# A change to a kernel

A Trainium2 kernel in raw Bass. Each change is traced through the code before it is run; then its result is given, and at the end why.

## The inputs

From the reference program:

~~~python
kernel_name = 'mk_vit_tower_cls_d1_tok_img4096_r4_da1356'
~~~

The reference program's inputs, by name, type and shape:

~~~text
x: float32 [64, 128, 64, 2]
cls_tok: float32 [1, 1, 1024]
L0_tok_log_dt: float32 [128]
L0_tok_B: float32 [128, 64, 2]
L0_tok_inv_A_real: float32 [128, 64]
L0_tok_A_imag: float32 [128, 64]
L0_attn_Lambda_ri: float32 [64, 2]
L0_attn_p_ri: float32 [64, 2]
L0_attn_q_ri: float32 [64, 2]
L0_attn_Vc_ri: float32 [64, 64, 2]
L0_attn_Ct_ri: float32 [1, 64, 2]
L0_attn_Bp: float32 [64, 1]
L0_attn_D: float32 [1]
L0_attn_log_step: float32 [1]
L0_ffn_W_base: float32 [1024, 1024]
L0_ffn_b_base: float32 [1024]
L0_ffn_W_router: float32 [8, 1024]
L0_ffn_b_router: float32 [8]
L0_ffn_lora_A: float32 [8, 1024, 16]
L0_ffn_lora_B: float32 [8, 16, 1024]
~~~

## The kernel

This version passes the check below. Parts that the changes do not touch are left out, as marked.

~~~python
from contextlib import ExitStack
import numpy as np
import concourse.bass as bass
from concourse import mybir
F32 = mybir.dt.float32
F32R = mybir.dt.float32r
I32 = mybir.dt.int32
U16 = mybir.dt.uint16
ALU = mybir.AluOpType
ACT = mybir.ActivationFunctionType
AX = mybir.AxisListType
P = 128
C = 64
H = 128
N = 64
L = 1024
NB = L // P
E = 8
RK = 16
ER = E * RK
AR = ER + E
WA = AR + L
CUTS = (0, 386, 774, WA)
NC = len(CUTS) - 1
TH = P // C
TILES = H // TH
NE, NF = 8, 16
PW = NB + NE + NF
EPS = 1e-5
MAGIC = 12582912.0
MAGIC13 = 1536.0
TWO_PI = float(np.float32(6.2831850))
# ... lines 33 to 41 left out
def shape_tables():
    f = np.float32
    ident = np.eye(P, dtype=f)
    power = np.concatenate([128 * np.arange(NB), 16 * np.arange(NE), np.arange(NF)])
    phase = np.zeros((P, PW))
    phase[0::2, 0:NB + NE] = 0.25
    powers = np.concatenate([np.broadcast_to(power, (P, PW)), phase], 1).astype(f)
    half = np.pi * np.arange(L) / L
    half = np.stack([np.cos(half), np.sin(half)]).astype(f)
# ... lines 51 to 53 left out
    twiddle = np.concatenate([np.cos(ang), -np.sin(ang)], 2) / L
    k = np.arange(1, E + 1)
    mean_of_top = np.tril(np.ones((E, E))) / k[:, None]
    sparse = np.concatenate([mean_of_top.ravel(), -1.0 / k])
    mask = np.triu(np.ones((P, P)))
# ... lines 59 to 65 stand in the diff
        "k_half": np.concatenate([half[0], half[1]], 1),
        "k_small": small.astype(f),
        "k_sparse": sparse.astype(f),
    }
def laid_out(a):
    def paired(m):
        return np.repeat(m, 2, axis=0)
    def halves(m):
        return np.tile(m.reshape(N, -1), (2, 1))
    def rows(v):
# ... lines 76 to 99 left out
def raw(t, offset, dims):
    return bass.AP(tensor=t.tensor, offset=offset, ap=[list(d) for d in dims])
def build(nc, a, out, dbg=None):
    with ExitStack() as ctx:
        def sb(name, shape, dt=F32):
            return ctx.enter_context(nc.sbuf_tensor(name, shape, dt))
# ... lines 106 to 109 left out
        with nc.sbuf_tensor("early", [P, 7, L], F32) as early:
            pass
        g_hi, g_lo = sb("g_hi", [P, TH, NB, C], F32R), sb("g_lo", [P, TH, NB, C], F32R)
        h1_lo = sb("h1_lo", [P, NB, P], F32R)
        h2_hi, h2_lo = sb("h2_hi", [P, 2, NB, P], F32R), sb("h2_lo", [P, 2, NB, P], F32R)
# ... lines 115 to 121 stand in the diff
        t_hi, t_lo = sb("t_hi", [P, L], F32R), sb("t_lo", [P, L], F32R)
        t_sum_hi, t_sum_lo = sb("t_sum_hi", [P, 5 * P], F32R), sb("t_sum_lo", [P, 5 * P], F32R)
        t_first = sb("t_first", [P, P])
        neg_cum = sb("neg_cum", [P, L])
        biases = sb("biases", [P, L + 2 * E + E * E])
        bias, b_router, sparse = biases[:, 0:L], biases[:, L:L + E], biases[:, L + E:]
        planes_t = sb("planes_t", [P, 7, P])
        cls_hi, cls_lo = sb("cls_hi", [P, NB], F32R), sb("cls_lo", [P, NB], F32R)
# ... lines 130 to 137 stand in the diff
        q_a, q_b = sb("q_a", [P, TH, P]), sb("q_b", [P, TH, P])
        q_hi, q_lo = sb("q_hi", [P, TH, P], F32R), sb("q_lo", [P, TH, P], F32R)
        h1_t = sb("h1_t", [P, NB, P])
        h1_hi = sb("h1_hi", [P, NB, P], F32R)
        h1, h2 = sb("h1", [P, L]), sb("h2", [P, L])
# ... lines 143 to 153 left out
        top_sums = sb("top_sums", [P, E, E])
        tau1 = sb("tau1", [P, 1])
# ... lines 156 to 162 stand in the diff
        p_b = psum("p_b", 1024)
        p_f = psum("p_f", NC * 512)
        names = ("ld_first ld_second ld_third ld_half ld_small ld_const ld_clst ld_cls ld_ar ld_lora ld_bias ld_x0 ld_x1 "
# ... lines 166 to 172 stand in the diff
                 "h1T h1_t h1hi h1lo h1cut h1go h1turn h1_sb mvar1 rs1 y_mm u_out u_added h2_s h2cut h2go h2turn h2_t h2hi h2lo mvar2 rs2 h2b "
                 "ar_mm base0 gated hwT hw_split u_done u_hi_s u_split o_mm fin").split()
        S = {n: sem(n) for n in names}
# ... lines 176 to 185 left out
        def pieces(space, widths):
            at, found = 0, []
# ... lines 188 to 191 left out
        LH = L // 2
# ... lines 193 to 209 left out
        ar_raw = ar_flat.rearrange("p (k n) -> p k n", k=NB)
# ... lines 211 to 219 left out
        inv_re, inv_im = h1[:, 0:LH], h2[:, 0:LH]
        t_rev = h2[:, :]
        w_raw = (h2_bias[:, 0, :], h2_bias[:, 1, :], res[:, 0, :], res[:, 1, :]) + tuple(early[:, i, :] for i in (3, 5, 4, 6))
        u = q_b[:, :, :].rearrange("p h b -> p (h b)")
        u_hi, u_lo = t_hi[:, 6 * P:8 * P], t_lo[:, 6 * P:8 * P]
# ... lines 225 to 232 stand in the diff
            return words.bitcast(U16).rearrange("p (l r) -> p r l", r=2)
        def by_head_psum(bank):
            return bank[:, :].rearrange("p (h a c) -> p h a c", h=TH, a=NB)
# ... lines 236 to 242 left out
        def bcast(ap, axis, count):
            shape = list(ap.shape)
            shape.insert(axis, count)
            return ap.unsqueeze(axis).broadcast_to(shape)
# ... lines 247 to 254 left out
        def step_chain(eng, name):
            count = [0]
            def own(ins):
                count[0] += 1
                ins.then_inc(S[name], 1)
            def start():
                count[0] = 0
                eng.sem_clear(S[name])
            own.start, own.wait = start, lambda: eng.wait_ge(S[name], count[0])
            return own
        mul, add, sub = ALU.mult, ALU.add, ALU.subtract
# ... lines 266 to 295 left out
        def _(sp):
            def load(dst, src, s):
                sp.dma_start(dst, src).then_inc(S[s], 16)
# ... lines 299 to 309 left out
            load(ident4[:, :], a["k_ident"], "ld_const")
            load(ar_flat, a["low_rank"], "ld_ar")
# ... lines 312 to 318 stand in the diff
                load(x_in[:, t % 2, :], x_tiles[:, t - 1, :], f"ld_x{t % 2}")
            load(lora_b, a["lora_b"], "ld_lora")
            for i in range(6, 8):
                load_w(i)
            load(biases[:, 0:L + E + E * E + E], raw(a["biases"], 0, [[0, P], [1, L + E + E * E + E]]), "ld_bias")
            sp.wait_ge(S["s4_sum"], 1)
            load(h1[:, :], raw(a["cls"], 0, [[0, P], [1, L]]), "ld_cls")
            sp.wait_ge(S["s4_ktc"], 1)
            sp.dma_start(raw(kpad, P, [[P, NB], [1, P]]), k_rows).then_inc(S["k_out"], 16)
            sp.wait_ge(S["k_out"], 32)
            sp.dma_start(t_rev, raw(kpad, 1, [[1, P], [1, L]])).then_inc(S["k_back"], 16)
            def load_x(t, par):
                load(x_in[:, par, :], x_tiles[:, bass.ds(t - 1, 1), :].rearrange("p t f -> p (t f)"), f"ld_x{par}")
            def store(t, par):
                for k in range(TH):
                    dst = out[:, bass.ds(TH * t + k - 1, 1), :].rearrange("c a l -> c (a l)")
                    sp.dma_start(dst, res[k * C:(k + 1) * C, par, :]).then_inc(S[f"stored{par}"], 16)
            def turn_h1(t):
                sp.wait_ge(S["h1cut"], t)
                sp.sem_inc(S["h1go"], 1)
                sp.dma_start_transpose(h1_turned[:, :, :], h1_halves[:, :, :].rearrange("p r l -> p (r l)"))\
                    .then_inc(S["h1turn"], 16)
            def turn_h2(t):
                sp.wait_ge(S["h2cut"], t)
                sp.sem_inc(S["h2go"], 1)
                sp.dma_start_transpose(h2_turned[:, :, :], h2_halves).then_inc(S["h2turn"], 16)
            sp.wait_ge(S["x_ps"], 1)
            load_x(3, 1)
            sp.wait_ge(S["x_ps"], 2)
            load_x(4, 0)
            turn_h1(1)
            sp.wait_ge(S["x_ps"], 3)
# ... lines 351 to 355 left out
            def turn(t, par, more):
                if more:
                    sp.wait_ge(S["x_ps"], t + 3)
# ... lines 359 to 363 left out
                sp.wait_ge(S["fin"], NC * t + NC)
# ... lines 365 to 370 left out
            sp.wait_ge(S["stored0"], 16 + 32 * (TILES // 2))
            sp.wait_ge(S["stored1"], 32 * (TILES // 2))
# ... lines 373 to 376 left out
        def sum_of_kernel(pe):
            for bank in range(2):
                cols = slice(512 * bank, 512 * bank + 512)
                last = pe.matmul(p_b[:, cols], ones[:, :], cum_blocks[:, cols], start=True, stop=True)
            last.then_inc(S["cum_mm"], 1)
        def sums_of_blocks(pe):
            for cols in (slice(0, 4 * P), slice(4 * P, 5 * P)):
                pe.matmul(p_b[:, cols], exch, t_rev[:, P + cols.start:P + cols.stop], start=True, stop=False)
                last = pe.matmul(p_b[:, cols], exch, t_rev[:, 3 * P + cols.start:3 * P + cols.stop], start=False, stop=True)
            last.then_inc(S["t_sum_s"], 1)
        def triangle(pe, bank, start, stop):
            hi = 4 * bank + 4
            for j in range(4 * bank, hi - 1):
                three(pe, p_a[:, j * P:hi * P], h1_hi[:, j, :], h1_lo[:, j, :], t_hi[:, 0:(hi - j) * P], t_lo[:, 0:(hi - j) * P],
                      start and j == 4 * bank, False)
            return pe.matmul(p_a[:, (hi - 1) * P:hi * P], h1_t[:, hi - 1, :], t_first[:, :], start=False, stop=stop)
# ... lines 393 to 400 stand in the diff
                pe.wait_ge(S["w_cent"], i + 1)
                if i in W_BEFORE:
                    pe.wait_ge(S["w_hi_s"], W_BEFORE[i] + 1)
                    pe.wait_ge(S["w_lo_s"], W_BEFORE[i] + 1)
                for k in range(NB):
                    last = pe.transpose(w_turned[i][:, k * P:(k + 1) * P], w_raw[i][:, k * P:(k + 1) * P], ident)
                last.then_inc(S["w_tr"], 1)
            pe.wait_ge(S["ld_const"], 16)
            turn_w(0)
            pe.wait_ge(S["p_chain"], 1)
            pe.wait_ge(S["ld_ar"], 16)
            for k in range(NB):
                last = pe.matmul(p_s[:, 256:256 + AR], ones[:, :], ar_raw[:, k, :], start=(k == 0), stop=(k == NB - 1))
            last.then_inc(S["ar_mean"], 1)
            turn_w(1)
# ... lines 416 to 429 stand in the diff
            pe.matmul(p_s[:, 64:80], dft_cos, at3[:, NB:3 * NB], start=True, stop=False)
            pe.matmul(p_s[:, 64:80], dft_sin, at3[:, 0:2 * NB], start=False, stop=True).then_inc(S["s4_b"], 1)
            pe.wait_ge(S["s4_k"], 1)
            pe.transpose(p_s[0:NB, 128:256], kern, ident).then_inc(S["s4_kt"], 1)
            turn_w(3)
            pe.wait_ge(S["w_hi_s"], 2)
            pe.wait_ge(S["w_lo_s"], 2)
            pe.wait_ge(S["k_back"], 16)
            pe.matmul(p_f[:, 0:512], exch, t_rev[:, 0:512], start=True, stop=True)
            pe.matmul(p_f[:, 512:6 * P], exch, t_rev[:, 512:6 * P], start=True, stop=True).then_inc(S["t_rev"], 1)
            pe.wait_ge(S["cum_blk"], 1)
            pe.wait_ge(S["w_hi_s"], 3)
            pe.wait_ge(S["w_lo_s"], 3)
# ... lines 443 to 446 left out
            pe.wait_ge(S["w_hi_s"], 4)
            pe.wait_ge(S["w_lo_s"], 4)
            def step(t, par, turn):
                n = t if isinstance(t, int) else None
                cur, feed, nxt = n is None or n <= TILES, n is None or n >= 1, n is None or n < TILES
                prv = 1 - par
                if cur:
                    pe.wait_ge(S["h1hi"], t + 1)
                    pe.wait_ge(S["h1lo"], t + 1)
                    if feed:
                        pe.wait_ge(S["h2_s"], 2 * t)
                    if n == 1:
# ... lines 459 to 471 stand in the diff
                    for i in range(2):
                        for x, out_block, at in ((2 + i, 4, 1 - i), (i, 6, 3 - i)):
                            last = three(pe, p_a[:, out_block * P:(out_block + 2) * P], h1_hi[:, x, :], h1_lo[:, x, :],
# ... lines 475 to 488 stand in the diff
                    pe.wait_ge(S["h2lo"], t)
                    feed_forward(t, prv, 0, n)
                if nxt:
# ... lines 492 to 494 left out
                    for h in range(TH):
                        g_of = [g[:, h, :, :].rearrange("p a c -> p (a c)") for g in (g_hi, g_lo)]
# ... lines 497 to 507 stand in the diff
                    pe.wait_ge(S["hw_split"], 2 * t)
                    if n == 1:
                        pe.wait_ge(S["lb_done"], 1)
                    for c in range(NC):
                        bank, w = product(c)
                        at = c * 512 + (AR if c == 0 else 0)
# ... lines 514 to 518 left out
            def feed_forward(t, prv, c, n):
                if n is None or n >= 2:
                    pe.wait_ge(S["fin"], NC * (t - 2) + c + 1)
                bank, w = product(c)
                for k in range(NB):
# ... lines 524 to 528 left out
                    last = three(pe, p_f[:, bank], h2_hi[:, prv, k, :], h2_lo[:, prv, k, :], wa_hi[:, k, w], wa_lo[:, k, w],
                                 k == 0, c == 0 and k == NB - 1)
                if c == 0:
                    last.then_inc(S["ar_mm"], 1)
            steps(pe, step)
        @block.scalar
        def _(act):
            def mean_w(i):
# ... lines 537 to 539 left out
                act.activation(neg_cum[:, :], w_raw[i], ACT.Copy, scale=-1.0 / L, accum_out=w_mean[:, i:i + 1]).then_inc(S["w_mean"], 1)
# ... lines 541 to 543 left out
            def high_w(i):
# ... lines 545 to 555 stand in the diff
            act.wait_ge(S["ld_clst"], 16)
            act.activation(cls_hi[:, :], cls_columns, ACT.Copy).then_inc(S["cls_s"], 1)
            act.activation(h1_t[:, :, :], bcast(cls_columns, 2, P), ACT.Copy).then_inc(S["h1_t"], 1)
            act.wait_ge(S["cls_s"], 2)
            act.activation(h1_hi[:, :, :], bcast(cls_hi[:, :].bitcast(F32), 2, P), ACT.Copy).then_inc(S["h1hi"], 1)
            act.activation(h1_lo[:, :, :], bcast(cls_lo[:, :].bitcast(F32), 2, P), ACT.Copy).then_inc(S["h1lo"], 1)
# ... lines 562 to 564 left out
            act.wait_ge(S["s4_re"], 1)
            act.activation(s4_cos, inv_re, ACT.Square).then_inc(S["s4_sq"], 1)
            act.wait_ge(S["s4_d"], 1)
            act.activation(s4_sin, inv_im, ACT.Square).then_inc(S["s4_sq"], 1)
# ... lines 569 to 571 left out
            act.activation(sin_om, phase, ACT.Sin).then_inc(S["ssm_s"], 1)
            act.activation(sin_half, phase, ACT.Sin, scale=0.5).then_inc(S["ssm_s"], 1)
# ... lines 574 to 577 left out
            act.activation(size_flat[:, 0:FIRST_HEADS * PW], size_flat[:, 0:FIRST_HEADS * PW], ACT.Exp).then_inc(S["size_done"], 1)
# ... lines 579 to 588 left out
            act.wait_ge(S["p_chain"], 3)
            act.activation(gate[:, 0:1], minus_half[:, :], ACT.Sin)
            def high_q(t):
                act.wait_ge(S["q_done"], t)
                act.activation(q_hi[:, :, :], q_a[:, :, :], ACT.Copy).then_inc(S["q_hi_s"], 1)
            def x_to_psum(t, par, turn):
                act.wait_ge(S[f"ld_x{par}"], 16 * (turn + 1))
                act.activation(x_psum, x_in[:, par, :], ACT.Copy).then_inc(S["x_ps"], 1)
            def high_g(t):
                act.wait_ge(S["g_done"], t)
                act.activation(flat(g_hi), flat(g_a), ACT.Copy).then_inc(S["g_hi_s"], 1)
            def high_h1(t):
                act.wait_ge(S["h1_t"], t + 1)
                act.activation(h1_hi[:, :, :], h1_t[:, :, :], ACT.Copy).then_inc(S["h1hi"], 1)
            def take_h1(t, bank):
                act.wait_ge(S["h1T"], t)
                act.activation(by_head(h1_t), by_head_psum(bank), ACT.Copy).then_inc(S["h1_t"], 1)
                high_h1(t)
            def part_h1(t):
                act.activation(h1_halves[:, :, :], halves_of(flat_t(h1_t)), ACT.Copy).then_inc(S["h1cut"], 1)
            act.wait_ge(S["cum_in"], 1)
            for r in range(NB):
                last = act.activation(cum_blocks[:, r * P:(r + 1) * P], mask, ACT.Identity, scale=kern[:, r:r + 1],
                                      bias=prefix[:, r:r + 1])
            last.then_inc(S["cum_blk"], 1)
            high_w(3)
# ... lines 615 to 655 stand in the diff
                if cur and feed:
                    act.wait_ge(S["h2_s"], 2 * t + 2)
                    act.wait_ge(S["h2lo"], t)
                    act.activation(h2_halves.rearrange("p (r l) -> p r l", r=2), halves_of(h2[:, :]), ACT.Copy).then_inc(S["h2cut"], 1)
# ... lines 660 to 684 stand in the diff
                if cur and feed:
                    act.wait_ge(S["h2turn"], 16 * t)
                    act.activation(halves_of(flat_t(h2_t)), h2_turned[:, :, :].rearrange("p (r k) c -> p r (k c)", r=2), ACT.Copy)\
                        .then_inc(S["h2_t"], 1)
                    act.wait_ge(S["h2_t"], t + 1)
                    act.activation(h2_hi[:, par, :, :], h2_t[:, :, :], ACT.Copy).then_inc(S["h2hi"], 1)
                if more:
                    high_q(t + 2)
            steps(act, step)
# ... lines 694 to 700 stand in the diff
            def make_u(t):
                if not (isinstance(t, int) and (t == 0 or t >= TILES)):
                    pool.wait_ge(S["q_done"], t + 1)
                pool.wait_ge(S["h1_t"], t + 1)
                pool.tensor_tensor(u.rearrange("p (k c) -> p k c", k=2), h1_t[:, 2:4, :], h1_t[:, 0:2, :], ALU.subtract)\
                    .then_inc(S["u_done"], 1)
            def low_u(t):
                pool.wait_ge(S["u_hi_s"], t + 1)
                pool.tensor_tensor(u_lo, u, u_hi.bitcast(F32), ALU.subtract).then_inc(S["u_split"], 1)
            pool.wait_ge(S["cls_s"], 1)
            pool.tensor_tensor(cls_lo[:, :], cls_columns, cls_hi[:, :].bitcast(F32), ALU.subtract).then_inc(S["cls_s"], 1)
# ... lines 712 to 731 left out
            tt(turns_l, tmp, turns_h, sub)
            pool.sem_inc(S["turns"], 1)
            low_u(0)
            pool.wait_ge(S["ld_third"], 32)
# ... lines 736 to 749 stand in the diff
                    own(pool.tensor_tensor(uw_prod[:, k, :, :, :], power[:, par, :, :, 0:NB],
                                           bcast(planes_t[:, f:f + 2, heads(t)], 3, NB), ALU.mult))
                own.wait()
                last = pool.tensor_tensor(uw[:, par, :, :, :], uw_prod[:, :, 0, :, :], uw_prod[:, :, 1, :, :], ALU.add)
                last.then_inc(S["power_done"], 1)
            def make_q(t, par):
                if isinstance(t, int) and t == 1:
                    pool.wait_ge(S["u_split"], 1)
                else:
                    pool.wait_ge(S["u_split"], t - 1)
                z16 = [power[:, par, k, :, NB:NB + NE] for k in range(2)]
                z1_sin, z1_cos = (power[:, par, k, :, NB + NE:PW] for k in range(2))
                for q, x, y in ((q_a, z16[0], z1_cos), (q_b, z16[1], z1_sin)):
                    own(pool.tensor_tensor(q[:, :, :].rearrange("p h (i j) -> p h i j", i=NE), bcast(x, 3, NF), bcast(y, 2, NE), ALU.mult))
                own.wait()
                pool.tensor_tensor(q_a[:, :, :], q_a[:, :, :], q_b[:, :, :], ALU.add).then_inc(S["q_done"], 1)
# ... lines 766 to 768 left out
            def low_q(t):
                pool.wait_ge(S["q_hi_s"], t)
                if not (isinstance(t, int) and t == 1):
                    pool.wait_ge(S["h1T"], t - 1)
                pool.tensor_tensor(q_lo[:, :, :], q_a[:, :, :], q_hi[:, :, :].bitcast(F32), ALU.subtract).then_inc(S["q_split"], 1)
            def low_g(t):
                pool.wait_ge(S["g_hi_s"], t)
                pool.tensor_tensor(flat(g_lo), flat(g_a), flat(g_hi).bitcast(F32), ALU.subtract).then_inc(S["g_split"], 1)
            def low_h2(t, par):
                pool.wait_ge(S["h2hi"], t + 1)
                if isinstance(t, int) and t < 2:
                    pool.wait_ge(S["w_tr"], 6 + 2 * t)
                pool.tensor_tensor(h2_lo[:, par, :, :], h2_t[:, :, :], h2_hi[:, par, :, :].bitcast(F32), ALU.subtract)\
                    .then_inc(S["h2lo"], 1)
            def make_rstd2(t, par):
                pool.wait_ge(S["mvar2"], t + 1)
                own(pool.tensor_tensor(v_eps[:, 1:2], mv2[:, 1:2], eps[:, :], ALU.add))
                own.wait()
                pool.tensor_tensor(rstd2[:, par, :], v_eps[:, 1:2], minus_half[:, :], ALU.pow).then_inc(S["rs2"], 1)
            def step(t, par, turn):
                n = t if isinstance(t, int) else None
                cur, feed, nxt = n is None or n <= TILES, n is None or n >= 1, n is None or n < TILES
                more = n is None or n < TILES - 1
# ... lines 792 to 794 left out
                if cur:
# ... lines 796 to 798 left out
                    own(pool.tensor_tensor(v_eps[:, 0:1], mv1[:, 1:2], eps[:, :], ALU.add))
                    own.wait()
                    pool.tensor_tensor(rstd1[:, :], v_eps[:, 0:1], minus_half[:, :], ALU.pow).then_inc(S["rs1"], 1)
# ... lines 802 to 811 stand in the diff
                    pool.wait_ge(S["h2_s"], 2 * t + 2)
                    if n is None or n >= 2:
                        pool.wait_ge(S["fin"], NC * (t - 1))
                    pool.tensor_tensor(h2_bias[:, par, :], h2[:, :], bias, ALU.add).then_inc(S["h2b"], 1)
                    if n != 0:
# ... lines 817 to 838 stand in the diff
            ts(one_cos, sin_half, 1.0, None, add)
# ... lines 840 to 855 left out
            tt(planes_t[:, 3, :], tmp, tmp2, add)
            ts(planes_t[:, 6, :], planes_t[:, 3, :], sign)
            tt(tmp, ei, across, mul)
            tt(tmp2, er, along, mul)
# ... lines 860 to 870 stand in the diff
            pool.wait_ge(S["ld_bias"], 16)
            steps(pool, step)
        @block.vector
        def _(dve):
# ... lines 875 to 886 left out
            dve.scalar_tensor_tensor(out=inv_im, in0=s4_cos, scalar=lam[:, 1:2], in1=inv_im, op0=mul, op1=sub).then_inc(S["s4_re"], 1)
            dve.wait_ge(S["s4_re"], 1)
            dve.sem_inc(S["s4_d"], 1)
# ... lines 890 to 901 left out
            dve.wait_ge(S["s4_sq"], 2)
# ... lines 903 to 906 left out
            dve.sem_inc(S["s4_v"], 1)
# ... lines 908 to 942 left out
            dve.sem_inc(S["s4_at"], 1)
            exp_poly(r, p, range(0, 4))
            dve.wait_ge(S["s4_b"], 1)
# ... lines 946 to 949 left out
            dve.sem_inc(S["s4_k"], 1)
            tt(prod[:, 0:NB * NB].rearrange("p (r q) -> p r q", r=NB), earlier.rearrange("p (r q) -> p r q", r=NB), bcast(kern, 1, NB), mul)
            dve.tensor_reduce(prefix, prod[:, 0:NB * NB].rearrange("p (r q) -> p r q", r=NB), AX.X, add).then_inc(S["cum_in"], 1)
            dve.wait_ge(S["s4_kt"], 1)
            dve.tensor_copy(k_rows, p_s[0:NB, 128:256]).then_inc(S["s4_ktc"], 1)
# ... lines 955 to 959 left out
            def low_w(i):
                dve.wait_ge(S["w_hi_s"], i + 1)
                cols = slice(AR + i * P, AR + (i + 1) * P)
                dve.tensor_tensor(wa_lo[:, :, cols], w_turned[i].rearrange("p (k o) -> p k o", k=NB),
                                  wa_hi[:, :, cols].bitcast(F32), sub).then_inc(S["w_lo_s"], 1)
            own = step_chain(dve, "v_step")
# ... lines 966 to 985 stand in the diff
                own(ins)
            def aggregate(s, mv, name):
                own.wait()
                dve.bn_aggr(mv[:, :], st[:, s, :, :].rearrange("p a b -> p (a b)")).then_inc(S[name], 1)
            def products(t, par):
                if not (isinstance(t, int) and t == 1):
                    dve.wait_ge(S["g_split"], t - 1)
                dve.wait_ge(S["x_ps"], t)
                dve.wait_ge(S["power_done"], t)
                for k, g in enumerate((g_a, g_b)):
                    x = x_psum[:, k * TH * C:(k + 1) * TH * C].rearrange("p (h c) -> p h c", h=TH)
                    ins = dve.tensor_tensor(g[:, :, :, :], bcast(x, 2, NB), bcast(uw[:, par, k, :, :], 3, C), mul)
                ins.then_inc(S["g_prod"], 1)
            def gate_step(prv):
# ... lines 1000 to 1009 left out
                dve.tensor_tensor(hw[:, :].rearrange("p (e r) -> p e r", e=E), p_f[:, 0:ER].rearrange("p (e r) -> p e r", e=E),
                                  bcast(gate[:, :], 2, RK), mul).then_inc(S["gated"], 1)
            def finish(prv, c, gated=True):
                at = 512 * c + (AR if c == 0 else 0)
# ... lines 1014 to 1017 left out
            def centre_low_rank():
                dve.wait_ge(S["ar_mean"], 1)
                dve.scalar_tensor_tensor(out=ar_raw, in0=bcast(p_s[:, 256:256 + AR], 1, NB), scalar=-1.0 / L, in1=ar_raw,
                                         op0=mul, op1=add).then_inc(S["ar_cent"], 1)
            def low_h1(t, bank):
                dve.wait_ge(S["h1hi"], t + 1)
                dve.tensor_tensor(by_head(h1_lo), by_head_psum(bank), by_head(h1_hi).bitcast(F32), sub).then_inc(S["h1lo"], 1)
            def step(t, par, turn):
                n = t if isinstance(t, int) else None
                cur, feed, nxt = n is None or n <= TILES, n is None or n >= 1, n is None or n < TILES
                more = n is None or n < TILES - 1
                prv = 1 - par
                own.start()
                def centre(half):
                    cols = slice(512 * half, 512 * half + 512)
                    dve.wait_ge(S["y_mm"], 2 * t + 1 + half)
# ... lines 1034 to 1039 left out
                if cur:
                    if feed:
                        dve.wait_ge(S["h1_sb"], t)
                        stats(h1, 0)
# ... lines 1044 to 1049 stand in the diff
                    own(dve.tensor_tensor(p_a[:, 4 * P:6 * P], p_a[:, 4 * P:6 * P], u_y[:, :], sub))
                    dve.tensor_tensor(p_a[:, 6 * P:8 * P], p_a[:, 6 * P:8 * P], u_y[:, :], add).then_inc(S["u_added"], 1)
# ... lines 1052 to 1056 left out
                    if feed:
                        dve.wait_ge(S["h2b"], t)
                    residual(0)
                    own.wait()
# ... lines 1061 to 1070 stand in the diff
                    stats(h2, 1)
                    aggregate(1, mv2, "mvar2")
                if feed:
# ... lines 1074 to 1076 left out
                    if n is None or n >= 3:
                        dve.wait_ge(S[f"stored{prv}"], 32 * turn - 16 * par)
# ... lines 1079 to 1084 left out
                if n == 1:
                    dve.wait_ge(S["lb_hi_s"], 1)
                    dve.tensor_tensor(lb_lo[:, :], lora_b, lb_hi[:, :].bitcast(F32), sub).then_inc(S["lb_done"], 1)
                if n in (2, 3):
# ... lines 1089 to 1095 stand in the diff
                    dve.tensor_tensor(hw_lo[:, :], hw_psum, hw_hi[:, :].bitcast(F32), sub).then_inc(S["hw_split"], 1)
                if more and n != 0:
                    products(t + 2, par)
                if feed:
# ... lines 1100 to 1102 left out
            own.start()
            low_w(0)
# ... lines 1105 to 1124 stand in the diff
_INS = ["x", "cls_tok", "L0_tok_log_dt", "L0_tok_B", "L0_tok_inv_A_real", "L0_tok_A_imag", "L0_attn_Lambda_ri",
        "L0_attn_p_ri", "L0_attn_q_ri", "L0_attn_Vc_ri", "L0_attn_Ct_ri", "L0_attn_Bp", "L0_attn_D",
# ... lines 1127 to 1141 left out
~~~

## The check

Each version is built for the chip and then run in the instruction-level simulator with its race detector on. The run must end, and the outputs must be finite and agree with the reference within bounds. A version can fail by a data race, a semaphore race, a deadlock, NaN or inf, wrong values, a read of memory that it has not written, or a refusal by the build. The simulator fills memory that was never written with NaN and refuses most reads of bytes that still belong to an earlier tile. The race detector takes semaphore waits and drains, with what follows from them, as order. Queue order serves between TensorE's matmuls and transposes, except in the row-tile case below; on another engine it does not order a compute instruction's write after an earlier compute instruction's read, whatever the distance. It also counts as data races, when nothing orders them, two engines on one PSUM bank and 32-partition quadrant, reads included; two matmuls from different row tiles of one tiling mode into one bank and quadrant; and two Pool instructions in which different Q7 cores both read or both write the same 16 partitions, the cores being counted from each operand's start partition. A wait on an engine's compute instruction covers its earlier compute instructions. Most reads of SBUF or PSUM bytes last written under another tensor's name are refused, padding included.

## Change 1, to the kernel above

~~~diff
--- before.py
+++ after.py
@@ -59,7 +59,7 @@
     sign = np.where(np.arange(P) % 2, -1.0, 1.0)[:, None]
     earlier = np.broadcast_to(np.tril(np.ones((NB, NB)), -1).reshape(1, -1), (P, NB * NB))
     small = np.concatenate([half[0].reshape(P, NB), half[1].reshape(P, NB), twiddle.reshape(P, NB * 2 * NB), sign, mask, earlier], 1)
-    half = np.repeat(half.reshape(2, P, 2, NB // 2).transpose(0, 2, 1, 3).reshape(2, 2, L // 2), N, axis=1)
+    half = np.repeat(half.reshape(2, 2, L // 2), N, axis=1)
     return {
         "k_ident": np.concatenate([ident, ident[::-1], np.cos(ps), np.sin(ps)], 1).astype(f),
         "k_powers": powers,
@@ -115,7 +115,6 @@
         ident4 = sb("ident4", [P, 4 * P])
         ident, exch = ident4[:, 0:P], ident4[:, P:2 * P]
         dft_cos, dft_sin = ident4[:, 2 * P:3 * P], ident4[:, 3 * P:4 * P]
-        ones_r = sb("ones_r", [P, P], F32R)
         ones = sb("ones", [P, P])
         wa_hi, wa_lo = sb("wa_hi", [P, NB, WA], F32R), sb("wa_lo", [P, NB, WA], F32R)
         lb_hi, lb_lo = sb("lb_hi", [P, L], F32R), sb("lb_lo", [P, L], F32R)
@@ -130,8 +129,8 @@
         size = sb("size", [P, H, PW])
         powers = sb("powers", [P, 2 * PW])
         x_in = sb("x_in", [P, 2, 2 * TH * C])
-        turn_f, turn_l, turn_k = (sb(n, [P, TH, PW]) for n in ("turn_f", "turn_l", "turn_k"))
-        angle, wave = sb("angle", [P, 2, TH, PW]), sb("wave", [P, 2, TH, PW])
+        turn_f, turn_l, turn_k = (sb(n, [P, 2 * TH, PW]) for n in ("turn_f", "turn_l", "turn_k"))
+        angle, wave = sb("angle", [P, 2, 2 * TH, PW]), sb("wave", [P, 2, 2 * TH, PW])
         power = sb("power", [P, 2, 2, TH, PW])
         uw_prod, uw = sb("uw_prod", [P, 2, 2, TH, NB]), sb("uw", [P, 2, 2, TH, NB])
         g_a, g_b = sb("g_a", [P, TH, NB, C]), sb("g_b", [P, TH, NB, C])
@@ -156,7 +155,7 @@
         hw = sb("hw", [P, ER])
         hw_hi, hw_lo = sb("hw_hi", [P, P], F32R), sb("hw_lo", [P, P], F32R)
         w_mean = sb("w_mean", [P, NB])
-        zero_row = sb("zero_row", [1, P])
+        zero_row = q_a[0:1, 0, :]
         kpad = nc.dram_tensor("kpad", [1, P + L], F32, kind="Internal").ap()
         p_x = psum("p_x", 512)
         p_a = psum("p_a", 1024)
@@ -166,7 +165,7 @@
                  "ld_w0 ld_w1 ld_w2 ld_w3 ld_w4 ld_w5 ld_w6 ld_w7 k_out k_back stored0 stored1 "
                  "v_chain g_chain p_chain v_step g_step "
                  "exp_done em1_done alpha_s a_sum a_abs turns ssm_r ssm_s planes_done size_e size_done "
-                 "s4_re s4_d s4_sq s4_v s4_half s4_sum s4_at s4_b s4_k s4_kt s4_ktc cum_in cum_mm cum_done "
+                 "s4_re s4_d s4_sq s4_v s4_sum s4_at s4_b s4_k s4_kt s4_ktc cum_in cum_mm cum_done "
                  "t_rev t_hi_s t_first_s t_split t_sum_s t_sum_hi_s t_sum_done lb_hi_s lb_done "
                  "w_mean w_cent cls_s h2_tr cum_blk w_tr w_hi_s w_lo_s ar_mean ar_cent ar_hi_s ar_done size_rest rest_done "
                  "angles waves turn_low power_done x_ps g_prod g_done g_hi_s g_split q_done q_hi_s q_split "
@@ -225,8 +224,8 @@
         cls_columns = top_sums[:, 0, :]
         k_rows = hw[0:NB, :]
         x_tiles = a["x"].rearrange("p t k h c -> p t (k h c)")
-        def heads(t):
-            return bass.ds(TH * (t - 1), TH)
+        def heads(t, tiles=1):
+            return bass.ds(TH * (t - 1), TH * tiles)
         def flat(t):
             return t[:, :, :, :].rearrange("p h a c -> p (h a c)")
         def halves_of(words):
@@ -312,7 +311,7 @@
             for i in range(1, 4):
                 load_w(i)
             sp.wait_ge(S["p_chain"], 2)
-            sp.dma_start(raw(kpad, 0, [[P, 1], [1, P]]), zero_row[:, :]).then_inc(S["k_out"], 16)
+            sp.dma_start(raw(kpad, 0, [[P, 1], [1, P]]), zero_row).then_inc(S["k_out"], 16)
             for i in range(4, 6):
                 load_w(i)
             for t in (1, 2):
@@ -393,8 +392,8 @@
         def product(c):
             return slice(512 * c, 512 * c + CUTS[c + 1] - CUTS[c]), slice(CUTS[c], CUTS[c + 1])
         p_s = p_f[:, 1024:1536]
-        w_turned = tuple({"a": p_a[:, :], "b": p_b[:, :], "f": p_f[:, 0:1024]}[bank] for bank in "afbafffb")
-        W_BEFORE = {3: 0, 5: 4, 6: 5}
+        w_turned = tuple({"a": p_a[:, :], "b": p_b[:, :], "f": p_f[:, 0:1024]}[bank] for bank in "afbaffbf")
+        W_BEFORE = {3: 0, 5: 4, 7: 5}
         @block.tensor
         def _(pe):
             def turn_w(i):
@@ -416,14 +415,11 @@
             pe.wait_ge(S["s4_v"], 1)
             z = z_ends.rearrange("p (j r) -> p j r", r=3)
             for q in range(NB):
-                half, nth = divmod(q, NB // 2)
-                rows = slice(half * N, half * N + N)
-                o = p_s[:, NB * q:NB * q + NB].rearrange("p (j r) -> p j r", r=2)
-                if q == NB // 2:
-                    last.then_inc(S["s4_half"], 1)
-                    pe.wait_ge(S["s4_half"], 1)
-                pe.matmul(o, inv_re[rows, nth::NB // 2], z[rows, :, 1:3], start=True, stop=False)
-                last = pe.matmul(o, inv_im[rows, nth::NB // 2], z[rows, :, 0:2], start=False, stop=True)
+                for half in range(2):
+                    rows = slice(half * N, half * N + N)
+                    o = p_s[rows, NB * q:NB * q + NB].rearrange("p (j r) -> p j r", r=2)
+                    pe.matmul(o, inv_re[rows, q::NB], z[rows, :, 1:3], start=True, stop=False)
+                    last = pe.matmul(o, inv_im[rows, q::NB], z[rows, :, 0:2], start=False, stop=True)
             last.then_inc(S["s4_sum"], 1)
             turn_w(2)
             pe.wait_ge(S["s4_at"], 1)
@@ -459,13 +455,13 @@
                         pe.wait_ge(S["h2_t"], 1)
                     triangle(pe, 0, True, True).then_inc(S["y_mm"], 1)
                     if n == 0:
-                        turn_w(4)
                         pe.wait_ge(S["cum_done"], 1)
                         sums_of_blocks(pe)
                     if n == 1:
                         turn_w(6)
+                    triangle(pe, 1, True, False)
+                    if n == 1:
                         turn_w(7)
-                    triangle(pe, 1, True, False)
                     if n == 0:
                         pe.wait_ge(S["t_sum_hi_s"], 1)
                         pe.wait_ge(S["t_sum_done"], 1)
@@ -475,14 +471,18 @@
                                          t_sum_hi[:, at * P:(at + 2) * P], t_sum_lo[:, at * P:(at + 2) * P],
                                          False, i == 1 and out_block == 6)
                     if n == 1:
-                        pe.wait_ge(S["w_hi_s"], NB)
-                        pe.wait_ge(S["w_lo_s"], NB)
+                        pe.wait_ge(S["w_hi_s"], 7)
+                        pe.wait_ge(S["w_lo_s"], 7)
                     pe.wait_ge(S["u_split"], t + 1)
                     for i in range(2):
                         last = three(pe, u_psum, u_hi[:, i * P:(i + 1) * P], u_lo[:, i * P:(i + 1) * P],
                                      t_hi[:, (4 - i) * P:(6 - i) * P], t_lo[:, (4 - i) * P:(6 - i) * P], i == 0, i == 1)
                     last.then_inc(S["y_mm"], 1)
+                if n == 0:
+                    turn_w(4)
                 if n == 1:
+                    pe.wait_ge(S["w_hi_s"], NB)
+                    pe.wait_ge(S["w_lo_s"], NB)
                     pe.wait_ge(S["ar_done"], 1)
                 if feed:
                     pe.wait_ge(S["h2hi"], t)
@@ -497,11 +497,11 @@
                         last = three(pe, p_b[:, h * 512:(h + 1) * 512], q_hi[:, h, :], q_lo[:, h, :], *g_of, True, True)
                     last.then_inc(S["h1T"], 1)
                 if n == 0:
-                    turn_w(5)
                     pe.wait_ge(S["h2_s"], 2)
                     for k in range(NB):
                         last = pe.transpose(p_a[:, k * P:(k + 1) * P], h2[:, k * P:(k + 1) * P], ident)
                     last.then_inc(S["h2_tr"], 1)
+                    turn_w(5)
                 if feed:
                     feed_forward(t, prv, 1, n)
                     feed_forward(t, prv, 2, n)
@@ -545,11 +545,12 @@
                 act.wait_ge(S["w_tr"], i + 1)
                 act.activation(wa_hi[:, :, AR + i * P:AR + (i + 1) * P], w_turned[i].rearrange("p (k o) -> p k o", k=NB), ACT.Copy)\
                     .then_inc(S["w_hi_s"], 1)
-            def waves(t):
-                act.wait_ge(S["angles"], t)
+            def waves(t, tiles=1):
+                n = TH * tiles
+                act.wait_ge(S["angles"], t + tiles - 1)
                 if not (isinstance(t, int) and t == 1):
                     act.wait_ge(S["power_done"], t - 1)
-                act.activation(wave[:, :, :, :], angle[:, :, :, :], ACT.Sin, scale=TWO_PI).then_inc(S["waves"], 1)
+                act.activation(wave[:, :, 0:n, :], angle[:, :, 0:n, :], ACT.Sin, scale=TWO_PI).then_inc(S["waves"], tiles)
             def high_u(t):
                 act.wait_ge(S["u_done"], t + 1)
                 act.activation(u_hi, u, ACT.Copy).then_inc(S["u_hi_s"], 1)
@@ -615,41 +616,46 @@
             x_to_psum(1, 1, 0)
             act.wait_ge(S["t_rev"], 1)
             act.activation(t_hi[:, 0:6 * P], p_f[:, 0:6 * P], ACT.Copy).then_inc(S["t_hi_s"], 1)
-            waves(1)
+            waves(1, 2)
             centre_w(6)
             centre_w(7)
             act.wait_ge(S["cum_mm"], 1)
             act.wait_ge(S["w_mean"], NB)
             act.activation(neg_cum[:, :], p_b[:, :], ACT.Copy, scale=-1.0).then_inc(S["cum_done"], 1)
             high_q(1)
-            high_w(4)
             act.wait_ge(S["t_sum_s"], 1)
             act.activation(t_sum_hi[:, :], p_b[:, 0:5 * P], ACT.Copy).then_inc(S["t_sum_hi_s"], 1)
-            high_g(1)
-            waves(2)
             act.wait_ge(S["ld_lora"], 16)
             act.activation(lb_hi[:, :], lora_b, ACT.Copy).then_inc(S["lb_hi_s"], 1)
+            high_g(1)
             def step(t, par, turn):
                 n = t if isinstance(t, int) else None
                 cur, feed, nxt = n is None or n <= TILES, n is None or n >= 1, n is None or n < TILES
                 more = n is None or n < TILES - 1
+                if n == 1:
+                    high_g(2)
                 if cur and feed:
                     act.wait_ge(S["h1turn"], 16 * t)
                     act.wait_ge(S["h2_s"], 2 * t)
                     act.activation(halves_of(h1[:, :]), h1_turned[:, :, :].rearrange("p (r k) c -> p r (k c)", r=2), ACT.Copy)\
                         .then_inc(S["h1_sb"], 1)
-                if nxt and feed:
+                if nxt and (n is None or n >= 2):
                     high_g(t + 1)
                 if n == 1:
-                    waves(3)
+                    waves(3, 2)
                 if more:
                     act.wait_ge(S["g_prod"], t + 1)
                     x_to_psum(t + 2, par, turn + 1)
+                if n == 0:
+                    act.wait_ge(S["ar_cent"], 1)
+                    act.activation(wa_hi[:, :, 0:AR], ar_raw, ACT.Copy).then_inc(S["ar_hi_s"], 1)
                 if cur:
                     act.wait_ge(S["y_mm"], 2 * t + 2)
                     if feed:
                         act.wait_ge(S["u_added"], t)
                     act.activation(u_y[:, :], u_psum, ACT.Copy).then_inc(S["u_out"], 1)
+                if n == 0:
+                    high_w(4)
                 if n in (3, 4):
                     act.wait_ge(S["size_rest"], n - 2)
                     act.activation(rest[n - 3], rest[n - 3], ACT.Exp).then_inc(S["rest_done"], 1)
@@ -660,25 +666,23 @@
                 if nxt:
                     take_h1(t + 1, p_b)
                     if n == 0:
-                        high_w(5)
                         act.wait_ge(S["h2_tr"], 1)
                         act.activation(flat_t(h2_t), p_a[:, :], ACT.Copy).then_inc(S["h2_t"], 1)
                         act.wait_ge(S["h2_t"], 1)
                         act.wait_ge(S["w_tr"], 5)
                         act.activation(h2_hi[:, par, :, :], h2_t[:, :, :], ACT.Copy).then_inc(S["h2hi"], 1)
-                        act.wait_ge(S["ar_cent"], 1)
-                        act.activation(wa_hi[:, :, 0:AR], ar_raw, ACT.Copy).then_inc(S["ar_hi_s"], 1)
+                        high_w(5)
                     high_u(t + 1)
+                    part_h1(t + 1)
                     if n == 0:
                         high_w(6)
                         high_w(7)
-                    part_h1(t + 1)
                 if feed:
                     act.wait_ge(S["hwT"], t)
                     if n is None or n >= 2:
                         act.wait_ge(S["o_mm"], NC * (t - 1))
                     act.activation(hw_hi[:, :], hw_psum, ACT.Copy).then_inc(S["hw_split"], 1)
-                if n is None or 0 < n < TILES - 2:
+                if n is None or 1 < n < TILES - 2:
                     waves(t + 3)
                 if n == 1:
                     act.wait_ge(S["w_tr"], 7)
@@ -694,7 +698,7 @@
         @block.gpsimd
         def _(pool):
             pool.memset(ones[:, :], 1.0).then_inc(S["p_chain"], 1)
-            pool.memset(zero_row[:, :], 0.0).then_inc(S["p_chain"], 1)
+            pool.memset(zero_row, 0.0).then_inc(S["p_chain"], 1)
             pool.memset(minus_half[:, :], -0.5).then_inc(S["p_chain"], 1)
             pool.memset(eps[:, :], EPS).then_inc(S["p_chain"], 1)
             ts, tt, stt, exp_reduce, exp_poly, exp_scale = arithmetic(pool, chain(pool, "g_chain"), scratch)
@@ -736,14 +740,15 @@
             pool.wait_ge(S["ld_small"], 16)
             ts(b_sign, b_swap, sign)
             own = step_chain(pool, "g_step")
-            def turns_low(t):
-                pool.tensor_tensor(turn_l[:, :, :], bcast(planes_t[:, 2, heads(t)], 2, PW), bcast(powers[:, 0:PW], 1, TH), ALU.mult)\
-                    .then_inc(S["turn_low"], 1)
-            def make_powers(t, par):
+            def turns_low(t, tiles=1):
+                n = TH * tiles
+                pool.tensor_tensor(turn_l[:, 0:n, :], bcast(planes_t[:, 2, heads(t, tiles)], 2, PW), bcast(powers[:, 0:PW], 1, n), ALU.mult)\
+                    .then_inc(S["turn_low"], tiles)
+            def make_powers(t, par, at=0):
                 pool.wait_ge(S["waves"], t)
                 if not isinstance(t, int):
                     pool.wait_ge(S["rest_done"], 2)
-                own(pool.tensor_tensor(power[:, par, :, :, :], wave[:, :, :, :], bcast(size[:, heads(t), :], 1, 2), ALU.mult))
+                own(pool.tensor_tensor(power[:, par, :, :, :], wave[:, :, TH * at:TH * at + TH, :], bcast(size[:, heads(t), :], 1, 2), ALU.mult))
                 own.wait()
                 for k in range(2):
                     f = 3 + 2 * k
@@ -802,10 +807,13 @@
                 if nxt and (n is None or n >= 2):
                     low_g(t + 1)
                 if n == 0:
-                    make_powers(2, 0)
-                if more:
+                    pool.wait_ge(S["ar_hi_s"], 1)
+                    pool.tensor_tensor(wa_lo[:, :, 0:AR], ar_raw, wa_hi[:, :, 0:AR].bitcast(F32), ALU.subtract).then_inc(S["ar_done"], 1)
+                if n == 1:
+                    make_powers(3, 1)
+                if more and n != 0:
                     make_q(t + 2, par)
-                if n is None or n < TILES - 2:
+                if n is None or 1 < n < TILES - 2:
                     pool.wait_ge(S["angles"], t + 2)
                     turns_low(t + 3)
                 if cur:
@@ -817,22 +825,24 @@
                         make_rstd2(t, par)
                 if nxt:
                     make_u(t + 1)
+                    if n == 0:
+                        low_h2(0, 0)
                     low_u(t + 1)
                 if n == 0:
-                    low_h2(0, 0)
-                    pool.wait_ge(S["ar_hi_s"], 1)
-                    pool.tensor_tensor(wa_lo[:, :, 0:AR], ar_raw, wa_hi[:, :, 0:AR].bitcast(F32), ALU.subtract).then_inc(S["ar_done"], 1)
+                    make_q(2, 0)
+                    pool.wait_ge(S["angles"], 2)
+                    turns_low(3, 2)
                     make_g(2)
+                    low_q(2)
                     make_rstd2(0, 0)
-                    low_q(2)
                     low_g(2)
-                if n is None or n < TILES - 2:
-                    make_powers(t + 3, 1 - par)
+                if n is None or 0 < n < TILES - 2:
+                    make_powers(t + 3, 1 - par, 1 if n == 1 else 0)
                 if more and n != 0:
                     make_g(t + 2)
                 if cur and n != 0:
                     low_h2(t, par)
-            turns_low(1)
+            turns_low(1, 2)
             pool.wait_ge(S["ssm_s"], 2)
             tt(sin_half, sin_half, sin_half, mul)
             ts(sin_half, sin_half, -2.0)
@@ -860,11 +870,10 @@
             tt(planes_t[:, 4, :], tmp, tmp2, sub)
             ts(planes_t[:, 5, :], planes_t[:, 4, :], sign, -1.0, mul, mul)
             own.start()
-            pool.wait_ge(S["angles"], 1)
-            turns_low(2)
             pool.wait_ge(S["size_done"], 1)
             make_powers(1, 1)
             make_q(1, 1)
+            make_powers(2, 0, 1)
             make_g(1)
             low_q(1)
             low_g(1)
@@ -966,20 +975,21 @@
             def then(ins):
                 own(ins)
                 own.wait()
-            def phases(t):
-                hs = heads(t)
-                then(dve.tensor_tensor(turn_f[:, :, :], bcast(planes_t[:, 1, hs], 2, PW), bcast(powers[:, 0:PW], 1, TH), mul))
-                then(dve.tensor_tensor(turn_f[:, :, :], turn_f[:, :, :], bcast(powers[:, PW:2 * PW], 1, TH), add))
-                dve.wait_ge(S["turn_low"], t)
-                then(dve.tensor_tensor(turn_k[:, :, :], turn_f[:, :, :], turn_l[:, :, :], add))
-                then(dve.tensor_scalar(turn_k[:, :, :], turn_k[:, :, :], MAGIC, -MAGIC, add, add))
-                then(dve.tensor_tensor(turn_f[:, :, :], turn_f[:, :, :], turn_k[:, :, :], sub))
+            def phases(t, tiles=1):
+                n, hs = TH * tiles, heads(t, tiles)
+                f, k, low = (buf[:, 0:n, :] for buf in (turn_f, turn_k, turn_l))
+                then(dve.tensor_tensor(f, bcast(planes_t[:, 1, hs], 2, PW), bcast(powers[:, 0:PW], 1, n), mul))
+                then(dve.tensor_tensor(f, f, bcast(powers[:, PW:2 * PW], 1, n), add))
+                dve.wait_ge(S["turn_low"], t + tiles - 1)
+                then(dve.tensor_tensor(k, f, low, add))
+                then(dve.tensor_scalar(k, k, MAGIC, -MAGIC, add, add))
+                then(dve.tensor_tensor(f, f, k, sub))
                 if not (isinstance(t, int) and t == 1):
                     dve.wait_ge(S["waves"], t - 1)
-                then(dve.tensor_tensor(angle[:, 0, :, :], turn_f[:, :, :], turn_l[:, :, :], add))
-                then(dve.tensor_scalar(turn_k[:, :, :], angle[:, 0, :, :], 0.25, None, ALU.is_gt))
-                dve.scalar_tensor_tensor(out=angle[:, 1, :, :], in0=angle[:, 0, :, :], scalar=0.25, in1=turn_k[:, :, :],
-                                         op0=add, op1=sub).then_inc(S["angles"], 1)
+                then(dve.tensor_tensor(angle[:, 0, 0:n, :], f, low, add))
+                then(dve.tensor_scalar(k, angle[:, 0, 0:n, :], 0.25, None, ALU.is_gt))
+                dve.scalar_tensor_tensor(out=angle[:, 1, 0:n, :], in0=angle[:, 0, 0:n, :], scalar=0.25, in1=k,
+                                         op0=add, op1=sub).then_inc(S["angles"], tiles)
             def stats(src, s):
                 for half in range(2):
                     ins = dve.bn_stats(st[:, s, half, :], src[:, 512 * half:512 * half + 512])
@@ -1044,6 +1054,8 @@
                         aggregate(0, mv1, "mvar1")
                     dve.wait_ge(S["mvar1"], t + 1)
                     centre(0)
+                    if n == 0:
+                        centre_low_rank()
                     centre(1)
                     own.wait()
                     dve.wait_ge(S["u_out"], t + 1)
@@ -1061,10 +1073,10 @@
                     dve.wait_ge(S["u_added"], t + 1)
                     residual(1)
                     if n == 0:
+                        low_w(4)
                         low_h1(1, p_b)
+                        products(2, 0)
                         low_w(5)
-                        centre_low_rank()
-                        products(2, 0)
                     if feed:
                         dve.wait_ge(S["rs2"], t)
                     dve.wait_ge(S["h2_s"], 2 * t + 2)
@@ -1089,7 +1101,9 @@
                     hs = slice(FIRST_HEADS + (n - 2) * REST, FIRST_HEADS + (n - 1) * REST)
                     dve.tensor_tensor(size[:, hs, :], bcast(alpha[:, hs], 2, PW), bcast(powers[:, 0:PW], 1, REST),
                                       mul).then_inc(S["size_rest"], 1)
-                if n is None or n < TILES - 2:
+                if n == 0:
+                    phases(3, 2)
+                elif n is None or 1 < n < TILES - 2:
                     phases(t + 3)
                 if feed:
                     dve.wait_ge(S["hw_split"], 2 * t - 1)
@@ -1105,20 +1119,17 @@
             low_w(1)
             low_w(2)
             dve.wait_ge(S["turns"], 1)
-            phases(1)
+            phases(1, 2)
             low_w(3)
             dve.wait_ge(S["t_hi_s"], 1)
             dve.tensor_tensor(t_lo[:, 0:6 * P], p_f[:, 0:6 * P], t_hi[:, 0:6 * P].bitcast(F32), sub).then_inc(S["t_split"], 1)
             dve.tensor_copy(t_first[:, :], p_f[:, 0:P]).then_inc(S["t_first_s"], 1)
             products(1, 1)
-            own.start()
-            phases(2)
-            dve.wait_ge(S["t_sum_hi_s"], 1)
-            dve.tensor_tensor(t_sum_lo[:, :], p_b[:, 0:5 * P], t_sum_hi[:, :].bitcast(F32), sub).then_inc(S["t_sum_done"], 1)
             dve.wait_ge(S["ld_cls"], 16)
             stats(h1, 0)
             aggregate(0, mv1, "mvar1")
-            low_w(4)
+            dve.wait_ge(S["t_sum_hi_s"], 1)
+            dve.tensor_tensor(t_sum_lo[:, :], p_b[:, 0:5 * P], t_sum_hi[:, :].bitcast(F32), sub).then_inc(S["t_sum_done"], 1)
             dve.wait_ge(S["ld_bias"], 16)
             dve.wait_ge(S["cum_done"], 1)
             steps(dve, step)
~~~

### Trace

**Step 1. Hunks in order.**
- `half` loses its transpose, so k_half has a new column order.
- `ones_r` is dropped.
- `turn_f/l/k`, `angle` and `wave` double to 2*TH = 4 heads.
- `zero_row` becomes `q_a[0:1, 0, :]`, and the memset and the DMA follow it.
- Semaphore `s4_half` is dropped.
- `heads(t, tiles)` is widened.
- `w_turned` becomes "afbaffbf", with W_BEFORE `{3: 0, 5: 4, 7: 5}`.
- The s4 matmuls write `p_s[rows, ...]` per half.
- On PE, turn_w(4), (5) and (7) move, and so do the w_hi_s/w_lo_s waits.
- On ACT, `waves(t, tiles)` appears; high_w(4), high_w(5), high_g and the ar_hi_s copy move.
- On Pool, turns_low and make_powers become paired; make_q(2), low_h2(0), the ar_done subtract and low_q(2) move.
- On DVE, `phases(t, tiles)` appears; centre_low_rank, low_w(4), products(2) and the t_sum_lo subtract move.

**Step 2. Does the new `half` order still put l on the right partition?** Before, half h, column 4p+nth held l = 8p+4h+nth, so block q = 4h+nth at partition p was l = 8p+q. Now half h holds l = 512h..512h+511, and `inv_re[rows, q::NB]` gives 64 columns with l = 512h+8p'+q. They go to partition 64h+p', which is 8(64h+p')+q. The mapping is the same. `small` reads `half` before it is rebound.

**Step 3. Do the two halves collide in bank 2 of p_f without `s4_half`?** Half 0 uses rows 0-63 and writes partitions 0-63 (quadrants 0, 1). Half 1 uses rows 64-127 and writes 64-127 (quadrants 2, 3). The Trainium skill's PSUM page says different quadrants of one bank may be accessed together, and that `first_mm` clears bits only in the quadrants written. Each (q, half) pair is start followed by accumulate, so no open group is cleared. `last` is the q=7, half=1 matmul, and it still raises s4_sum.

**Step 4. Who writes q_a after `zero_row`?** The DMA reads it and raises k_out. SP waits for 32 on k_out before the t_rev load; PE waits k_back 16 and raises t_rev; ACT waits t_rev 1 before `waves(1, 2)`; `make_powers(1, 1)` waits waves 1 before make_q(1) writes q_a. The chain orders the overwrite. q_a is allocated above the `zero_row` line.

**Step 5. Paired phases, counted.**
- turns_low(1, 2) takes turn_low to 2. phases(1, 2) waits 1+2-1 = 2 and takes angles to 2.
- waves(1, 2) waits angles 2 and gives waves 2.
- make_powers(1, 1) reads wave heads 0:2, and make_powers(2, 0, 1) reads heads 2:4. power_done reaches 2.
- turns_low(3, 2) waits angles 2 and gives 4. phases(3, 2) waits waves 2 and turn_low 4, giving angles 4.
- waves(3, 2) at n=1 waits angles 4 and power_done 2.
- Step 2: turns_low(5) waits angles 4, phases(5) waits turn_low 5, and waves(5) waits power_done 4, which tiles 3 and 4 supply in step 1.

The later trips up to TILES-3 keep the old single form. Slices `TH*at` stay within 4 heads.

**Step 6. w turns.** turn_w(4) is in f, and high_w(4) and low_w(4) follow it. turn_w(5) waits w_hi_s and w_lo_s 5. DVE reaches low_w(4) after residual(1), with no wait on w 5 in front of it. turn_w(4) raises w_tr to 5 before ACT writes h2_hi[0], and turn_w(5) raises it to 6 before low_h2(0, 0). PE itself shows no cycle here.

**Step 7. The Pool order in step 0, with make_q(2) moved.** Previously `if more: make_q(t + 2, par)` ran at n=0 before `make_u(t + 1)`. Now the line is `if more and n != 0`, and make_q(2, 0) stands later:

`if nxt: make_u(t + 1)` / `if n == 0: low_h2(0, 0)` / `low_u(t + 1)` / `if n == 0: make_q(2, 0)`.

Does anything in front of make_q(2, 0) need it? make_u reads:

`if not (isinstance(t, int) and (t == 0 or t >= TILES)): pool.wait_ge(S["q_done"], t + 1)`.

The call at n=0 is make_u(1). t is the integer 1, neither 0 nor ≥ 64, so the wait is emitted: q_done ≥ 2.

**Step 8. What can bring q_done to 2?** The printed increment is the last line of make_q: `.then_inc(S["q_done"], 1)`. The preamble calls make_q(1, 1), so q_done is 1. No make_q runs on Pool between that call and make_u(1): the printed step-0 lines there are the ar_done subtract, the skipped `more and n != 0`, the skipped turns_low, and the rstd1 work. The next make_q is make_q(2, 0), on the same Pool queue behind the blocked wait.

Could an omitted line raise it? high_q(t) waits q_done t, which fits one increment per tile. The omitted lines 766-768 sit where make_g would be defined. Nothing printed supplies a second increment. make_u itself is outside every hunk, so its wait is unchanged.

**Step 9. Does the stall reach other engines?** Pool stops at q_done ≥ 2. u_done stays at 1, so ACT stops in high_u(1), which waits u_done 2. PE stops by step 1 at u_split 2. DVE cannot pass the wait in phases(3, 2) for turn_low 4, since turns_low(3, 2) follows make_q(2, 0). SP waits for `fin`, which never comes. No other engine increments q_done, so nothing releases Pool.

**Step 10. Remaining places, briefly.** centre_low_rank reads p_f bank 2 in step 0 while PE uses p_a, p_b and p_f[0:1024]; bank 2 is next written by feed_forward at n=1, after ar_done. make_powers(2, 0, 1) rewrites uw_prod after make_q(1)'s `own.wait()`, which covers the earlier add. Compute increments of 2 (`then_inc(S["waves"], tiles)`) sit oddly beside the Trainium skill's overview, which says compute semaphores increment by 1; that would be a build matter, and a less likely one.

**Step 11. Weighing.** Certain on every schedule: Pool waits for q_done 2 at make_u(1) while its only source is a later instruction of the same in-order queue. The possible build objection to an increment of 2 is weak. No race found stands in front of the stall. The forecast is a deadlock in step 0, before tile 1's u is made.

Verdict before the run: it deadlocks (chance of passing: 3 in 100).

### Result

The version deadlocked.

~~~text
DeadlockException: Deadlock detected!
simulate(): machine quiescent with 15 timeline(s) still parked — deadlock:
  Core 0: PL waits for an instruction of its own.
  The program has branches, so an instruction said to be still to come may never run.
  Core 0: PL is stuck at I-2602 (EventSemaphore, just before kernel.py:709): q_done (Sem186) is 1 and must be >= 2. PL I-2613 (TensorTensor, kernel.py:7
~~~

## Trying a fix

Steps 7 and 8 found it: `PL` at I-2602 is `make_u(1)`, with `q_done` at 1 of 2; I-2613, where the message is cut, is likely `make_q(2, 0)`. The moved call reverses `q_b`'s owners: `make_u(1)` drops the wait; `make_q(2, 0)` needs `u_split` 2.

~~~diff
--- before.py
+++ after.py
@@ -704,5 +704,5 @@
             ts, tt, stt, exp_reduce, exp_poly, exp_scale = arithmetic(pool, chain(pool, "g_chain"), scratch)
             def make_u(t):
-                if not (isinstance(t, int) and (t == 0 or t >= TILES)):
+                if not (isinstance(t, int) and (t <= 1 or t >= TILES)):
                     pool.wait_ge(S["q_done"], t + 1)
                 pool.wait_ge(S["h1_t"], t + 1)
@@ -759,6 +759,6 @@
                 last.then_inc(S["power_done"], 1)
             def make_q(t, par):
-                if isinstance(t, int) and t == 1:
-                    pool.wait_ge(S["u_split"], 1)
+                if isinstance(t, int) and t <= 2:
+                    pool.wait_ge(S["u_split"], t)
                 else:
                     pool.wait_ge(S["u_split"], t - 1)
~~~

`make_u(1)` still waits for `h1_t` 2, which follows `h1T` 1 and so likely `q_split` 1, after `make_q(1, 1)` has read `q_b`. `u_split` 2 comes from `low_u(1)`, now ahead of `make_q(2, 0)`, and covers both readers of `u`. The new wait adds no visible cycle. A second fault in the many other moved lines, hidden by the stall, is the main risk; a pass is more likely than not. Chance of passing: 75 in 100.

The patched version passed the check.

The run confirms that Pool gets past `make_u(1)` and that no second fault shows; the patched version was not run on a chip. It cures the fault and gives up no part of the change. The forecast's likely `q_split` is a guess at left-out lines; printed lines suffice: ACT's `high_q(1)` waits `q_done` 1 before `take_h1(1)` raises `h1_t` to 2. Neither hunk was run alone.

## Why change 1 failed

The deciding rule is queue order, from the Trainium skill's PSUM page: GpSimdE queues are strict FIFO, so a Pool wait cannot be met by a later Pool instruction. A chip would therefore likely hang too (not run). Before the change, `make_q(2, 0)` came ahead of `make_u(1)` in step 0, so the same wait was safe, and `make_q(2, 0)` had only `u` of tile 0 to wait for.

The trace in hindsight. Steps 7 and 8 decided it, with the values the message prints.

Step 9 has false details. "PE stops by step 1 at u_split 2": PE first meets `pe.wait_ge(S["w_hi_s"], 7)`, and `high_w(6)` stands after the blocked `high_u(1)` on ACT, so `w_hi_s` stays 6. "SP waits for `fin`": SP stops earlier, in `turn_h1(1)` at `h1cut` 1, since `part_h1(1)` also follows `high_u(1)`.

Step 8 guesses what lines 766-768 hold; the message's `q_done` of 1 settles that no second increment ran. Its list of the printed step-0 lines before `make_u(1)` is also incomplete: it leaves out the `h2_bias` add, which raises `h2b` and not `q_done`, and the skipped `low_g`, `make_powers(3, 1)` and `make_rstd2` calls. Step 10's doubt about increments of 2 is settled for this check: the failing version got past the build, and the patched version keeps `then_inc(S["waves"], tiles)`.

To carry over. When a producer call is moved later in one engine's in-order stream, check every wait it then stands behind for a count that only it can supply, directly or through another engine, and recheck the buffers it shares with the calls it moved past, here `u` in `q_b`.
